# A change to a kernel

A Trainium2 kernel in raw Bass. Each change is traced through the code before it is run; then its result is given, and at the end why.

## The reference

~~~python
import numpy as np
import jax
import jax.numpy as jnp
def _softmax(x, axis=-1):
    return jax.nn.softmax(x, axis=axis)
def _gelu(x):
    return jax.nn.gelu(x, approximate=True)
def _silu(x):
    return jax.nn.silu(x)
def _sigmoid(x):
    return jax.nn.sigmoid(x)
def _layernorm(x, axis=-1, eps=1e-05):
    m = jnp.mean(x, axis=axis, keepdims=True)
    v = jnp.var(x, axis=axis, keepdims=True)
    return (x - m) / jnp.sqrt(v + eps)
def _scatter_add(tgt, idx, src, axis=0):
    return tgt.at[idx].add(src)
def _segment_sum(src, seg, n):
    return jax.ops.segment_sum(src, seg, n)
kernel_name = 'mk_gnn_resnorm_d1_gnn_r8_63f9d4'
def setup_inputs(seed: int=0):
    np.random.seed(seed)
    _w = jnp.asarray
    def _rec_inputs():
        import jax
        import jax.numpy as jnp
        _gk = jax.random.key(seed)
        x = -0.000202 + 1 * jax.random.normal(jax.random.fold_in(_gk, 1), (6250, 128), jnp.float32)
        src = jax.random.randint(jax.random.fold_in(_gk, 2), (100000,), 0, 6250, jnp.int32)
        dst = jax.random.randint(jax.random.fold_in(_gk, 3), (100000,), 0, 6250, jnp.int32)
        _o = jnp.argsort(dst, stable=True)
        src = src[_o]
        dst = dst[_o]
        edge_attr_128 = -8.16379e-05 + 0.999858 * jax.random.normal(jax.random.fold_in(_gk, 12), (100000, 128), jnp.float32)
        return (x, src, dst, edge_attr_128)
    x, src, dst, edge_attr_128 = _rec_inputs()
    def _L0_gnn_setup():
        import jax, jax.numpy as jnp
        import numpy as np
        N_NODES = 6250
        N_EDGES = 100000
        D_IN = 128
        N_HEADS = 8
        D_OUT = 16
        key = jax.random.key(seed)
        ks = jax.random.split(key, 10)
        HD = N_HEADS * D_OUT
        nfeat = jax.random.normal(ks[0], (N_NODES, D_IN), dtype=jnp.float32)
        efeat = jax.random.normal(ks[1], (N_EDGES, D_IN), dtype=jnp.float32)
        src = jax.random.randint(ks[2], (N_EDGES,), 0, N_NODES, dtype=jnp.int32)
        dst = jax.random.randint(ks[3], (N_EDGES,), 0, N_NODES, dtype=jnp.int32)
        W_fc = jax.random.normal(ks[4], (D_IN, HD), dtype=jnp.float32) * 0.05
        attn_l = jax.random.normal(ks[5], (N_HEADS, D_OUT), dtype=jnp.float32) * 0.05
        attn_r = jax.random.normal(ks[6], (N_HEADS, D_OUT), dtype=jnp.float32) * 0.05
        bias = jnp.zeros((HD,), dtype=jnp.float32)
        W_e = jax.random.normal(ks[7], (D_IN, HD), dtype=jnp.float32) * 0.05
        b_e = jnp.zeros((HD,), dtype=jnp.float32)
        return {'nfeat': nfeat, 'efeat': efeat, 'src': src, 'dst': dst, 'W_fc': W_fc, 'attn_l': attn_l, 'attn_r': attn_r, 'bias': bias, 'W_e': W_e, 'b_e': b_e}
    _L0_gnn_all = _L0_gnn_setup()
    _L0_gnn_in = {k: v for k, v in _L0_gnn_all.items() if k in ('W_fc', 'attn_l', 'attn_r', 'bias', 'W_e', 'b_e')}
    del _L0_gnn_all
    return {'x': x, 'src': src, 'dst': dst, 'edge_attr_128': edge_attr_128, 'L0_gnn_W_fc': _L0_gnn_in['W_fc'], 'L0_gnn_attn_l': _L0_gnn_in['attn_l'], 'L0_gnn_attn_r': _L0_gnn_in['attn_r'], 'L0_gnn_bias': _L0_gnn_in['bias'], 'L0_gnn_W_e': _L0_gnn_in['W_e'], 'L0_gnn_b_e': _L0_gnn_in['b_e']}
def reference(x, src, dst, edge_attr_128, L0_gnn_W_fc, L0_gnn_attn_l, L0_gnn_attn_r, L0_gnn_bias, L0_gnn_W_e, L0_gnn_b_e):
    import jax
    import jax.numpy as jnp
    def _L0_gnn_ref(nfeat, efeat, src, dst, W_fc, attn_l, attn_r, bias, W_e, b_e):
        import jax, jax.numpy as jnp
        import numpy as np
        N_NODES = 6250
        N_EDGES = 100000
        D_IN = 128
        N_HEADS = 8
        D_OUT = 16
        N = nfeat.shape[0]
        E = src.shape[0]
        H, D = attn_l.shape
        hf = nfeat @ W_fc
        h = hf.reshape(N, H, D)
        el = jnp.einsum('nhd,hd->nh', h, attn_l)
        er = jnp.einsum('nhd,hd->nh', h, attn_r)
        e = jax.nn.leaky_relu(el[src] + er[dst], negative_slope=0.2)
        m = jax.ops.segment_max(e, dst, num_segments=N)
        m = jnp.where(jnp.isfinite(m), m, jnp.zeros_like(m))
        ex = jnp.exp(e - m[dst])
        denom = jax.ops.segment_sum(ex, dst, num_segments=N)
        a = ex / denom[dst]
        agg = jax.ops.segment_sum(a[:, :, None] * h[src], dst, num_segments=N)
        gat = agg.reshape(N, H * D) + bias
        ones = jnp.ones((E,), dtype=nfeat.dtype)
        indeg = jax.ops.segment_sum(ones, dst, num_segments=N)
        sfeat = hf / (indeg + 1.0)[:, None]
        out = gat + sfeat
        ef = efeat @ W_e + b_e
        esum = jax.ops.segment_sum(ef, dst, num_segments=N)
        h_e = esum / jnp.maximum(indeg, 1.0)[:, None]
        return out + h_e
    x = _layernorm(x + _L0_gnn_ref(x, edge_attr_128, src, dst, L0_gnn_W_fc, L0_gnn_attn_l, L0_gnn_attn_r, L0_gnn_bias, L0_gnn_W_e, L0_gnn_b_e), axis=-1)
    return x
_drawn_inputs = setup_inputs
def setup_inputs(seed=0):
    import zlib
    import numpy as np
    out = dict(_drawn_inputs(seed))
    spreads = {'L0_gnn_bias': (0.0, 0.1), 'L0_gnn_b_e': (0.0, 0.1)}
    factors = {'L0_gnn_attn_l': 3.013, 'L0_gnn_attn_r': 8.0}
    for name, (base, spread) in spreads.items():
        noise = np.random.default_rng([zlib.crc32(name.encode()), seed]).standard_normal(out[name].shape)
        drawn = base * np.exp(spread * noise) if base else spread * noise
        out[name] = jnp.asarray(drawn.astype(out[name].dtype))
    for name, factor in factors.items():
        out[name] = (out[name] * factor).astype(out[name].dtype)
    return out
~~~

## The kernel

This version passes the check below. Parts that the changes do not touch are left out, as marked.

~~~python
import numpy as np
import concourse.bass as bass
from concourse import mybir
from contextlib import ExitStack
F32 = mybir.dt.float32
I32 = mybir.dt.int32
BF16 = mybir.dt.bfloat16
ENG = mybir.EngineType
ALU = mybir.AluOpType
ACT = mybir.ActivationFunctionType
AX = mybir.AxisListType
P = 128
BIG = float(2.0 ** 100)
BANK = 512
DEN_FLOOR = 1e-30
LN_EPS = 1e-5
SLOPE = 0.2
def top(v):
    return v.bitcast(BF16)[..., 1::2]
class Chain:
    def __init__(self, eng, sem, base):
        self.eng, self.sem, self.base, self.n = eng, sem, base, 0
    def done(self, ins):
        ins.then_inc(self.sem, 1)
        self.n += 1
    def after(self):
        self.eng.wait_ge(self.sem, self.base + self.n)
def gat_layer(nc, x, src, dst, ef, w_fc, attn_l, attn_r, bias, w_e, b_e, out):
    N, D = x.shape
    H, DH = attn_l.shape
    EPAD = src.shape[0]
    ET = EPAD // P
    NT = -(-N // P)
    TAIL = N - (NT - 1) * P
    MC = 16
    COLS = ET + NT + (-(ET + NT)) % MC
    NM = COLS // MC
    NB = -(-COLS // P)
    CP = NB * P
    KD = NT
    RING = 3
    Q = 4
    QC = MC // Q
    ONE, HF, EX, ROW = D, D + 1, 2 * D + 1, 2 * D + 1 + H
    RS = ROW + 1
    TW = D + H
    WC = D + 2 * H
    assert NM == 1 + RING * ((NM - 1) // RING) and MC * H == P
    XC = 4
    NXC = (NT - 1) // XC
    XR = 4
    assert NXC % XR == 0 and NXC * XC == NT - 1
    EB = 7
    NEB = NT // EB
    assert NEB * EB == NT
    with ExitStack() as ctx:
        def sb(name, shape, dt=F32):
            return ctx.enter_context(nc.sbuf_tensor(name, shape, dt))
        def sem(name):
            return ctx.enter_context(nc.semaphore(name))
        ctx.enter_context(nc.allow_non_contiguous_dma(reason="small tables, and one column of dst"))
        node_table = nc.dram_tensor("node_table", (N, TW), F32, kind="Internal").ap()
        tk_dram = nc.dram_tensor("tk_dram", (2, CP), I32, kind="Internal").ap()
        acc = sb("acc", [P, (NT + 1) * RS])
        rows = sb("rows", [P, RING, MC, RS])
        S = sb("S", [P, RING, MC, P])
        Sb = sb("Sb", [P, RING, MC, P], BF16)
        ST = sb("ST", [P, MC, P], BF16)
        er_tab = sb("er_tab", [P, (NT + 1) * H])
        er_rest = sb("er_rest", [P, 2, (NT + 1) * H])
        er3 = sb("er3", [P, (NT + 1) * 3 * H], BF16)
        ident_b = sb("ident_b", [P, P], BF16)
        ident = sb("ident", [P, P])
# ... lines 74 to 90 left out
        V = sb("V", [P, MC, 3, H + 1])
# ... lines 92 to 97 left out
        MH = MH3[:, 0, :, :]
# ... lines 99 to 109 left out
        we_sb = sb("we_sb", [P, D])
        attn_b = sb("attn_b", [P, 2, D])
        wa = sb("wa", [P, 2, D])
        bias_b = sb("bias_b", [P, D])
        be_b = sb("be_b", [P, D])
        def scratch(first, places, words):
            return (acc[:, first:first + places * XC * words].rearrange("p (h c d) -> p h c d", h=places, c=XC),
                    first + places * XC * words)
# ... lines 118 to 120 left out
        flat = rows[:, :, :, :].rearrange("p a b c -> p (a b c)")
        flat_S = S[:, :, :, :].rearrange("p a b c -> p (a b c)")
        W7 = NB * P
        def piece(n):
            return flat[:, MC * RS + n * W7:MC * RS + (n + 1) * W7]
        def piece_S(n, k=1):
            return flat_S[:, n * W7:(n + k) * W7]
# ... lines 128 to 149 left out
        def bank(name):
            return ctx.enter_context(nc.psum_tensor(name, [P, BANK], F32))
        ps_pair = ctx.enter_context(nc.psum_tensor("ps_pair", [P, 2 * BANK], F32))
        ps_main = [ps_pair[:, 0:BANK], ps_pair[:, BANK:2 * BANK]]
        ps_st = [bank("ps_st0"), bank("ps_st1")]
# ... lines 155 to 158 left out
        ps_proj = [ps_main, [ps_e, ps_t]]
# ... lines 160 to 163 left out
        s_w, s_bias, s_first = sem("s_w"), sem("s_bias"), sem("s_first")
# ... lines 165 to 177 left out
        s_idx, s_tick = sem("s_idx"), sem("s_tick")
# ... lines 179 to 188 left out
        s_mm, s_fl = sem("s_mm"), sem("s_fl")
        s_lx, s_ep = sem("s_lx"), sem("s_ep")
        s_es, s_est, s_estc, s_he, s_o, s_out = sem("s_es"), sem("s_est"), sem("s_estc"), sem("s_he"), sem("s_o"), sem("s_out")
        s_sq, s_var, s_std, s_rt = sem("s_sq"), sem("s_var"), sem("s_std"), sem("s_rt")
        block = ctx.enter_context(nc.Block())
        def fin(n):
            return flat[:, n * EB * D:(n + 1) * EB * D].rearrange("p (k d) -> p k d", d=D)
        x_f, hf_f, es_f, o_f, t_f = fin(0), fin(1), fin(2), fin(3), fin(4)
        esT_f = fin(5)
        sm = flat[:, 6 * EB * D:6 * EB * D + 128]
        def small(n):
            return sm[:, n * EB:(n + 1) * EB]
        den_f = flat[:, 6 * EB * D + 128:6 * EB * D + 128 + EB * H].rearrange("p (k h) -> p k h", h=H)
        rden_f = flat[:, 6 * EB * D + 256:6 * EB * D + 256 + EB * H].rearrange("p (k h) -> p k h", h=H)
        def columns(engine, table, m, n, most, pitch=MC):
            return nc.values_load_multi_w_load_instructions(
                table[0:1, bass.ds(m * pitch, n)], engines=(engine,), min_val=0, max_val=most,
                skip_runtime_bounds_check_because="the tables are counts that end at the shapes' numbers of tiles")[1]
        LOOPS = (NM - 2) // RING
        G16 = MC * 16
        @block.sync
        def _(sp):
# ... lines 211 to 214 left out
            sp.wait_ge(s_xz, 1)
            sp.dma_start(xin[0:TAIL, XR, 0, :], x[NXC * XC * P:N, :]).then_inc(s_x[XR], 16)
            sp.wait_ge(s_ti, 1)
            sp.dma_start(tk_dram[0, :].rearrange("(b p) -> p b", p=P), t_i[:, :]).then_inc(s_tk, 16)
# ... lines 219 to 230 left out
            sp.dma_start(bias_b[:, :], bias.partition_broadcast(P)).then_inc(s_bias, 16)
            sp.dma_start(be_b[:, :], b_e.partition_broadcast(P)).then_inc(s_bias, 16)
            sp.wait_ge(s_tkr, 32)
            def load_ef(m, r, first):
                ts = columns(ENG.SP, ttab, m, MC, ET - 1)
                for q in range(Q):
                    if not first:
                        sp.wait_ge(s_mm, (m - RING) * MC + (q + 1) * QC)
                    for c in range(q * QC, (q + 1) * QC):
                        sp.dma_start(rows[:, r, c, 0:D], ef[bass.ds(ts[c] * P, P), :]).then_inc(s_ef[r], 16)
            for m in range(RING + 1):
                if m == 1:
# ... lines 243 to 247 left out
            def load_fin(b, whole):
                for buf, table in ((x_f, x), (hf_f, node_table)):
                    if whole:
                        sp.dma_start(buf[:, :, :], table[bass.ds(b * (EB * P), EB * P), 0:D]
                                     .rearrange("(k p) d -> p k d", p=P)).then_inc(s_lx, 16)
                    else:
                        sp.dma_start(buf[:, 0:EB - 1, :], table[b * EB * P:(NT - 1) * P, 0:D]
                                     .rearrange("(k p) d -> p k d", p=P)).then_inc(s_lx, 16)
                        sp.dma_start(buf[0:TAIL, EB - 1, :], table[(NT - 1) * P:N, 0:D]).then_inc(s_lx, 16)
            sp.wait_ge(s_fl, COLS + 1)
            load_fin(0, True)
            def store_fin(b):
                sp.wait_ge(s_o, b + 1)
                sp.dma_start(out[bass.ds(b * (EB * P), EB * P), :].rearrange("(k p) d -> p k d", p=P),
                             o_f[:, :, :]).then_inc(s_out, 16)
            with sp.Fori(0, NEB - 2) as b:
                store_fin(b)
                load_fin(b + 1, True)
            store_fin(NEB - 2)
            load_fin(NEB - 1, False)
            sp.wait_ge(s_o, NEB)
            sp.dma_start(out[(NEB - 1) * EB * P:(NT - 1) * P, :].rearrange("(k p) d -> p k d", p=P),
                         o_f[:, 0:EB - 1, :]).then_inc(s_out, 16)
            sp.dma_start(out[(NT - 1) * P:N, :], o_f[0:TAIL, EB - 1, :]).then_inc(s_out, 16)
            sp.wait_ge(s_out, (NEB + 1) * 16)
        @block.gpsimd
        def _(pool):
            nc.gpsimd.memset(ident[:, :], 0.0).then_inc(s_id0, 1)
            pool.wait_ge(s_id0, 1)
            nc.gpsimd.affine_select(out=ident[:, :], in_=ident[:, :], compare_op=ALU.not_equal, fill=1.0, base=0,
                                    pattern=[[-1, P]], channel_multiplier=1).then_inc(s_id, 1)
            nc.gpsimd.iota(iota_row[:, :], [[1, P]], base=0, channel_multiplier=0,
                           allow_small_or_imprecise_dtypes=True).then_inc(s_iota, 1)
            nc.gpsimd.iota(tile_i[:, :], [[1, CP]], base=0, channel_multiplier=0).then_inc(s_iota, 1)
            nc.gpsimd.iota(sid_i[:, :], [[P, NB]], base=0, channel_multiplier=1).then_inc(s_iota, 1)
            pool.wait_ge(s_ti, 1)
            for table, into, s in ((src, scol_i, s_sg), (dst, dcol_i, s_dg)):
                for b in range(NB):
                    nc.gpsimd.indirect_dma_start(
                        out=into[:, b, :], out_offset=None, in_=table.rearrange("(t e) -> t e", e=P),
                        in_offset=bass.IndirectOffsetOnAxis(ap=t_i[:, b:b + 1], axis=0)).then_inc(s, 16)
            pool.wait_ge(s_ttc, 2)
            for h in range(XR):
                pool.wait_ge(s_tab[h], NXC // XR * 16)
            pool.wait_ge(s_tab[XR], 16)
            def gather(m, r, first):
                for q in range(Q):
                    if not first:
                        pool.wait_ge(s_mm, (m - RING) * MC + (q + 1) * QC)
                        pool.sem_inc(s_tick, 1)
                    if q == 0:
                        nc.gpsimd.tensor_copy(src_now[:, r, :], srcT[:, bass.ds(m * MC, MC)]).then_inc(s_idx, 1)
                        pool.wait_ge(s_idx, m + 1)
                        pool.sem_inc(s_tick, 1)
                    for c in range(q * QC, (q + 1) * QC):
                        nc.gpsimd.indirect_dma_start(
                            out=rows[:, r, c, HF:ROW], out_offset=None, in_=node_table[:, :],
                            in_offset=bass.IndirectOffsetOnAxis(ap=src_now[:, r, c:c + 1], axis=0)).then_inc(s_g[r], 16)
            for m in range(RING + 1):
                if m == 1:
                    pool.wait_ge(s_init, 1)
                gather(m, m % RING, m < RING)
            with pool.Fori(0, (NM - 1 - RING) // RING) as i:
                for j in range(RING):
                    gather(i * RING + (RING + 1 + j), (1 + j) % RING, False)
        @block.tensor
        def _(pe):
# ... lines 315 to 318 left out
            nc.tensor.matmul(ps_f[:, 0:ET // 2], ones_row[:, :], first_s[:, ET // 2:2 * (ET // 2)],
                             start=True, stop=True).then_inc(s_stbc, 1)
            pe.wait_ge(s_wcat, 1)
            def turn_x(c, h, tiles, loaded):
                pe.wait_ge(s_x[h], loaded)
                for a in range(tiles):
                    last = nc.tensor.transpose(ps_st[h % 2][:, a * P:(a + 1) * P], xin[:, h, a, :], ident[:, :])
                    last.then_inc(s_xt, 1)
            def project(c, h, tiles):
                pe.wait_ge(s_xtc, c + 1)
                for a in range(tiles):
# ... lines 330 to 345 left out
            def turn_table(table, banks):
                for j, bank_ in enumerate(banks):
                    blocks = range(j * 4, min(NB, j * 4 + 4))
                    for b in blocks:
                        last = nc.tensor.transpose(bank_[:, (b % 4) * P:(b % 4 + 1) * P], table[:, b, :], ident[:, :])
                    last.then_inc(s_tt, 1)
# ... lines 352 to 370 left out
            def exact(o, one_hot, parts):
                for s, part in enumerate(parts):
                    last = nc.tensor.matmul(o, one_hot, part, start=s == 0, stop=s == 2)
                return last
# ... lines 375 to 389 left out
            def sums(m, r, round_m):
                banks = columns(ENG.PE, btab, m, MC + 1, 1, MC + 1)
                pe.wait_ge(s_ef[r], round_m)
                pe.wait_ge(s_Sf, m + 1)
                pe.wait_ge(s_fl, m * MC + 1)
                with pe.If(banks[MC] < 1):
                    for c in range(MC):
                        if c % QC == 0:
                            pe.wait_ge(s_prod, m * Q + c // QC + 1)
                        if c == 0:
                            nc.tensor.matmul(ps_main[1][:, 0:ROW], zeros_b[:, :], Sb[:, r, 0:3, :]
                                             .rearrange("p c n -> p (c n)")[:, 0:ROW], start=True, stop=False,
                                             skip_group_check=True)
                            o = ps_main[0][:, 0:ROW]
                        else:
                            o = ps_pair[:, bass.ds(banks[c] * BANK, ROW)]
                        nc.tensor.matmul(o, S[:, r, c, :], rows[:, r, c, 0:ROW], start=c == 0, stop=True,
                                         skip_group_check=True).then_inc(s_mm, 1)
                with pe.Else():
                    for c in range(MC):
                        if c % QC == 0:
                            pe.wait_ge(s_prod, m * Q + c // QC + 1)
                        if c > 0:
                            pe.wait_ge(s_fl, m * MC + (c + 1))
                        nc.tensor.matmul(ps_main[0][:, 0:ROW], S[:, r, c, :], rows[:, r, c, 0:ROW],
                                         start=True, stop=True, skip_group_check=True).then_inc(s_mm, 1)
            def turn_el(m):
                pe.wait_ge(s_srep, m + 1)
                nc.tensor.transpose(start_t, start_rep[:, :, :].rearrange("p c h -> p (c h)"), ident[:, :])
                pe.wait_ge(s_elc, m + 1)
                nc.tensor.transpose(el_t, el_now[:, :, :].rearrange("p c h -> p (c h)"), ident[:, :]).then_inc(s_elt, 1)
            def turn_runs(m):
                pe.wait_ge(s_run, m + 1)
                nc.tensor.transpose(run_e, runmax[:, :], ident[:, :]).then_inc(s_rune, 1)
# ... lines 424 to 451 left out
            def slot(u, rn, rm, round_m, begin):
                if rm is not None:
                    sums(u - 1, rm, round_m)
                if begin:
                    turn_el(u + 1)
                maxima_to_edges(u)
                if begin:
                    turn_runs(u + 1)
                    turn_S(u + 1, rn)
                    maxima_to_nodes(u + 1, rn)
                    er_to_edges(u + 1)
# ... lines 463 to 473 left out
            sums(NM - 1, (NM - 1) % RING, ((NM - 1) // RING + 1) * G16)
            pe.wait_ge(s_bias, 48)
            def edge_part(b):
                pe.wait_ge(s_es, b + 1)
                for a in range(EB):
                    nc.tensor.transpose(ps_st[a // 4][:, (a % 4) * P:(a % 4 + 1) * P], es_f[:, a, :],
                                        ident[:, :]).then_inc(s_est, 1)
                pe.wait_ge(s_estc, 2 * b + 2)
                for a in range(EB):
                    nc.tensor.matmul(ps_main[a // 4][:, (a % 4) * P:(a % 4 + 1) * P], esT_f[:, a, :], we_sb[:, :],
                                     start=True, stop=True).then_inc(s_he, 1)
            with pe.Fori(0, NEB) as b:
                edge_part(b)
        @block.scalar
        def _(act):
            def load_x(c, h):
                act.dma_start(xin[:, h, :, :],
                              x[bass.ds(c * (XC * P), XC * P), :].rearrange("(k p) d -> p k d", p=P)).then_inc(s_x[h], 16)
            def turned(c, h, tiles):
                act.wait_ge(s_xt, c * XC + tiles)
                nc.scalar.activation(xT[:, h % 2, 0:tiles, :].rearrange("p k d -> p (k d)"),
                                     ps_st[h % 2][:, 0:tiles * P], ACT.Copy).then_inc(s_xtc, 1)
            def results(c, h, tiles, stored=None):
                for g in range(-(-tiles // 2)):
                    k = min(2, tiles - 2 * g)
                    if g == 0 and stored is not None:
                        act.wait_ge(s_tab[h], stored)
                    act.wait_ge(s_hf, c * XC + 2 * g + k)
                    v = ps_proj[h % 2][g][:, 0:k * WC].rearrange("p (k w) -> p k w", w=WC)
                    nc.scalar.activation(stage[:, h, 2 * g:2 * g + k, :], v[:, :, 0:TW], ACT.Copy).then_inc(s_er, 1)
# ... lines 504 to 525 left out
            def place_tables(n, table, banks):
                for j, bank_ in enumerate(banks):
                    w = min(CP, (j + 1) * BANK) - j * BANK
                    act.wait_ge(s_tt, n + j + 1)
                    nc.scalar.activation(table[:, j * BANK:j * BANK + w], bank_[:, 0:w], ACT.Copy).then_inc(s_ttc, 1)
# ... lines 531 to 550 left out
            def place_er(m):
                act.wait_ge(s_ere, m + 1)
                act.wait_ge(s_zd, m + 1)
                nc.scalar.activation(erS[:, :], er_e, ACT.Copy).then_inc(s_ers, 1)
            def stage_er(m):
                ks = columns(ENG.Activation, ktab, m, MC, KD)
                for c in range(MC):
                    nc.scalar.activation(er_now[:, c, :], er3[:, bass.ds(ks[c] * (3 * H), 3 * H)], ACT.Copy).then_inc(s_ern, 1)
            def take_el(m, r, round_g):
                act.wait_ge(s_g[r], round_g)
                nc.scalar.activation(el_now[:, :, :], rows[:, r, :, EX:ROW], ACT.Copy).then_inc(s_elc, 1)
                act.wait_ge(s_elt, m + 1)
                nc.scalar.activation(startS[:, :], start_t, ACT.Copy).then_inc(s_starts, 1)
            def weights(m, r):
                act.wait_ge(s_zd, m + 2)
                nc.scalar.activation(rows[:, r, :, EX:ROW], zd[:, :].rearrange("p (c h) -> p c h", h=H),
                                     ACT.Exp).then_inc(s_ex, 1)
            def widen(m, r):
                act.wait_ge(s_S, m + 1)
                nc.scalar.activation(S[:, r, :, :], Sb[:, r, :, :], ACT.Copy).then_inc(s_Sf, 1)
            def slot(u, r, rn, round_n, begin):
                if begin:
                    stage_er(u + 1)
                act.wait_ge(s_fd, u + 1)
                nc.scalar.activation(fac[:, :], fd[:, :], ACT.Exp).then_inc(s_fac, 1)
                if begin:
                    take_el(u + 1, rn, round_n)
                    place_ST(u + 1, 0)
                weights(u, r)
                if begin:
                    place_ST(u + 1, 1)
                    place_er(u + 1)
                    widen(u + 1, rn)
# ... lines 584 to 597 left out
            def last_stage(b):
                for a, tiles in ((0, 4), (1, EB - 4)):
                    act.wait_ge(s_est, b * EB + (4 if a == 0 else EB))
                    nc.scalar.activation(esT_f[:, 4 * a:4 * a + tiles, :].rearrange("p k d -> p (k d)"),
                                         ps_st[a][:, 0:tiles * P], ACT.Copy).then_inc(s_estc, 1)
                act.wait_ge(s_sq, b + 1)
                nc.scalar.activation(t_f[:, :, :], o_f[:, :, :], ACT.Square).then_inc(s_var, 1)
                act.wait_ge(s_std, b + 1)
                nc.scalar.activation(small(7), small(6), ACT.Sqrt).then_inc(s_rt, 1)
            with act.Fori(0, NEB) as b:
                last_stage(b)
        @block.vector
        def _(dve):
# ... lines 611 to 617 left out
            nc.vector.tensor_reduce(w_sb[:, D:WC].rearrange("p (a h) -> p a h", h=H),
                                    wa[:, :, :].rearrange("p a (h d) -> p a h d", d=DH),
                                    AX.X, ALU.add).then_inc(s_wcat, 1)
            dve.wait_ge(s_first, 16)
            dve.wait_ge(s_iota, 3)
# ... lines 623 to 707 left out
            def masks(m):
                cols = bass.ds(m * MC, MC)
                for rep_, table in ((kf_rep, kmask[:, 1, cols]), (kb_rep, kmask[:, 2, cols])):
                    nc.vector.tensor_scalar(rep_[:, :, :], table.unsqueeze(1).to_broadcast([P, H, MC]), 1.0, None,
                                            ALU.mult).then_inc(s_prep, 1)
            def starts(m):
                nc.vector.tensor_scalar(start_rep[:, :, :], startT[:, bass.ds(m * MC, MC)].unsqueeze(2)
                                        .to_broadcast([P, MC, H]), 1.0, None, ALU.mult).then_inc(s_srep, 1)
            def build(m, r):
                cols = bass.ds(m * MC, MC)
                nc.vector.tensor_tensor(Sb[:, r, :, :], iota_row[:, :].unsqueeze(1).to_broadcast([P, MC, P]),
                                        dlocT[:, cols].unsqueeze(2).to_broadcast([P, MC, P]),
                                        ALU.is_equal).then_inc(s_S, 1)
            def add_in(m, ks):
                def add(k, bank_):
                    a = acc[:, bass.ds(k * RS, ROW)]
                    return nc.vector.tensor_tensor(a, a, ps_main[bank_][:, 0:ROW], ALU.add)
                with dve.If(ks[MC - 1] - ks[0] < 2):
                    dve.wait_ge(s_mm, m * MC + MC)
                    add(ks[0], 0).then_inc(s_fl, MC // 2)
                    dve.wait_ge(s_fl, m * MC + (MC // 2 + 1))
                    add(ks[MC - 1], 1).then_inc(s_fl, MC // 2)
                with dve.Else():
                    for c in range(MC):
                        dve.wait_ge(s_mm, m * MC + (c + 1))
                        dve.wait_ge(s_fl, m * MC + (c + 1))
                        add(ks[c], 0).then_inc(s_fl, 1)
            def run_maxima(m):
                dve.wait_ge(s_starts, m + 1)
                nc.vector.tensor_tensor_scan(runmax[:, :], startS[:, :], el_t, -BIG, ALU.add, ALU.max).then_inc(s_run, 1)
            PARTS = 3
            SOFT = 17
# ... lines 740 to 848 left out
            add_in(NM - 1, columns(ENG.DVE, ktab, NM - 1, MC, KD))
            dve.wait_ge(s_fl, COLS + 1)
            EP = 20
            def rows_of(v):
                return v.unsqueeze(2).to_broadcast([P, EB, D])
            def batch(b, loaded):
                ep = Chain(dve, s_ep, b * EP)
                A = acc[:, bass.ds(b * (EB * RS), EB * RS)].rearrange("p (k w) -> p k w", w=RS)
                cnt = A[:, :, ONE:ONE + 1].rearrange("p k o -> p (k o)")
                ep.done(nc.vector.tensor_scalar(den_f, A[:, :, EX:ROW], DEN_FLOOR, None, ALU.max))
                ep.done(nc.vector.tensor_scalar(small(0), cnt, 1.0, None, ALU.max))
                ep.done(nc.vector.tensor_scalar(small(1), cnt, 1.0, None, ALU.add))
                ep.done(nc.vector.tensor_scalar(small(2), cnt, 1.0, None, ALU.min))
                ep.after()
                ep.done(nc.vector.reciprocal(rden_f, den_f))
                ep.done(nc.vector.reciprocal(small(3), small(0)))
                ep.done(nc.vector.reciprocal(small(4), small(1)))
                ep.after()
                nc.vector.tensor_tensor(es_f, A[:, :, 0:D], rows_of(small(3)), ALU.mult).then_inc(s_es, 1)
                ep.done(nc.vector.tensor_tensor(o_f.rearrange("p k (h d) -> p k h d", d=DH),
                                                A[:, :, HF:EX].rearrange("p k (h d) -> p k h d", d=DH),
                                                rden_f.unsqueeze(3).to_broadcast([P, EB, H, DH]), ALU.mult))
                dve.wait_ge(s_lx, loaded)
                ep.done(nc.vector.tensor_tensor(t_f, hf_f, rows_of(small(4)), ALU.mult))
                for other in (t_f, x_f, bias_b[:, :].unsqueeze(1).to_broadcast([P, EB, D])):
                    ep.after()
                    ep.done(nc.vector.tensor_tensor(o_f, o_f, other, ALU.add))
                ep.done(nc.vector.tensor_tensor(t_f, be_b[:, :].unsqueeze(1).to_broadcast([P, EB, D]),
                                                rows_of(small(2)), ALU.mult))
                ep.after()
                ep.done(nc.vector.tensor_tensor(o_f, o_f, t_f, ALU.add))
                dve.wait_ge(s_he, b * EB + EB)
                ep.after()
                for a, tiles in ((0, 4), (1, EB - 4)):
                    v = o_f[:, 4 * a:4 * a + tiles, :]
                    ep.done(nc.vector.tensor_tensor(v, v, ps_main[a][:, 0:tiles * P].rearrange("p (k d) -> p k d", d=D), ALU.add))
                ep.after()
                ep.done(nc.vector.tensor_reduce(small(5), o_f, AX.X, ALU.add))
                ep.after()
                ep.done(nc.vector.tensor_scalar(small(8), small(5), -1.0 / D, None, ALU.mult))
                ep.after()
                nc.vector.tensor_tensor(o_f, o_f, rows_of(small(8)), ALU.add).then_inc(s_sq, 1)
                dve.wait_ge(s_var, b + 1)
                ep.done(nc.vector.tensor_reduce(small(5), t_f, AX.X, ALU.add))
                ep.after()
                nc.vector.tensor_scalar(small(6), small(5), 1.0 / D, LN_EPS, ALU.mult, ALU.add).then_inc(s_std, 1)
                dve.wait_ge(s_rt, b + 1)
                ep.done(nc.vector.reciprocal(small(8), small(7)))
                ep.after()
                dve.wait_ge(s_sq, b + 1)
                nc.vector.tensor_tensor(o_f, o_f, rows_of(small(8)), ALU.mult).then_inc(s_o, 1)
                assert ep.n == EP, ep.n
            with dve.Fori(0, NEB - 1) as b:
                batch(b, b * 32 + 32)
                dve.wait_ge(s_out, b * 16 + 16)
            batch(NEB - 1, (NEB - 1) * 32 + 64)
def kernel(x, src, dst, edge_attr_128, L0_gnn_W_fc, L0_gnn_attn_l, L0_gnn_attn_r, L0_gnn_bias, L0_gnn_W_e, L0_gnn_b_e):
    import concourse.bacc as bacc
    from concourse.bass_utils import run_bass_kernel_spmd
    n, e = x.shape[0], src.shape[0]
    pad = -e % P
    past = -(-n // P) * P - 1
    arrays = {
        "x": x,
        "src": np.pad(np.asarray(src), (0, pad)),
        "dst": np.pad(np.asarray(dst), (0, pad), constant_values=past),
        "edge_attr": np.pad(np.asarray(edge_attr_128), ((0, pad), (0, 0))),
        "w_fc": L0_gnn_W_fc, "attn_l": L0_gnn_attn_l, "attn_r": L0_gnn_attn_r, "bias": L0_gnn_bias,
        "w_e": L0_gnn_W_e, "b_e": L0_gnn_b_e,
    }
    arrays = {k: np.ascontiguousarray(v) for k, v in arrays.items()}
    nc = bacc.Bacc("TRN2", target_bir_lowering=False, num_devices=1)
    args = [nc.dram_tensor(k, v.shape, mybir.dt.from_np(v.dtype), kind="ExternalInput").ap() for k, v in arrays.items()]
    out = nc.dram_tensor("out", x.shape, F32, kind="ExternalOutput").ap()
    gat_layer(nc, *args, out)
    return run_bass_kernel_spmd(nc, [arrays], core_ids=[0]).results[0]["out"]
~~~

## The check

Each version is built for the chip and then run in the instruction-level simulator with its race detector on. The run must end, and the outputs must be finite and agree with the reference within bounds. A version can fail by a data race, a semaphore race, a deadlock, NaN or inf, wrong values, a read of memory that it has not written, or a refusal by the build. The simulator fills memory that was never written with NaN and refuses most reads of bytes that still belong to an earlier tile. The race detector takes semaphore waits and drains, with what follows from them, as order. Queue order serves between TensorE's matmuls and transposes, except in the row-tile case below; on another engine it does not order a compute instruction's write after an earlier compute instruction's read, whatever the distance. It also counts as data races, when nothing orders them, two engines on one PSUM bank and 32-partition quadrant, reads included; two matmuls from different row tiles of one tiling mode into one bank and quadrant; and two Pool instructions in which different Q7 cores both read or both write the same 16 partitions, the cores being counted from each operand's start partition. A wait on an engine's compute instruction covers its earlier compute instructions. Most reads of SBUF or PSUM bytes last written under another tensor's name are refused, padding included.

## Change 1, to the kernel above

~~~diff
--- before.py
+++ after.py
@@ -187,19 +187,29 @@
         s_fd, s_fac, s_zd, s_ex, s_prod = sem("s_fd"), sem("s_fac"), sem("s_zd"), sem("s_ex"), sem("s_prod")
         s_soft, s_parts = sem("s_soft"), sem("s_parts")
         s_mm, s_fl = sem("s_mm"), sem("s_fl")
-        s_lx, s_ep = sem("s_lx"), sem("s_ep")
-        s_es, s_est, s_estc, s_he, s_o, s_out = sem("s_es"), sem("s_est"), sem("s_estc"), sem("s_he"), sem("s_o"), sem("s_out")
-        s_sq, s_var, s_std, s_rt = sem("s_sq"), sem("s_var"), sem("s_std"), sem("s_rt")
+        s_lx, s_ep = [sem("s_lx0"), sem("s_lx1")], sem("s_ep")
+        s_es, s_est, s_estc, s_he = sem("s_es"), sem("s_est"), sem("s_estc"), sem("s_he")
+        s_sc, s_be, s_t, s_added, s_o = sem("s_sc"), sem("s_be"), sem("s_t"), sem("s_added"), sem("s_o")
+        s_std, s_rt = sem("s_std"), sem("s_rt")
+        s_mean, s_sq, s_fin, s_tick2 = sem("s_mean"), sem("s_sq"), sem("s_fin"), sem("s_tick2")
+        s_out = [sem("s_out0"), sem("s_out1")]
         block = ctx.enter_context(nc.Block())
-        def fin(n):
-            return flat[:, n * EB * D:(n + 1) * EB * D].rearrange("p (k d) -> p k d", d=D)
-        x_f, hf_f, es_f, o_f, t_f = fin(0), fin(1), fin(2), fin(3), fin(4)
-        esT_f = fin(5)
-        sm = flat[:, 6 * EB * D:6 * EB * D + 128]
-        def small(n):
-            return sm[:, n * EB:(n + 1) * EB]
-        den_f = flat[:, 6 * EB * D + 128:6 * EB * D + 128 + EB * H].rearrange("p (k h) -> p k h", h=H)
-        rden_f = flat[:, 6 * EB * D + 256:6 * EB * D + 256 + EB * H].rearrange("p (k h) -> p k h", h=H)
+        def pairs(place):
+            a = flat[:, place * MC * RS:place * MC * RS + 4 * EB * D].rearrange("p (n k d) -> p n k d", n=4, d=D)
+            return a[:, 0:2, :, :], a[:, 2:4, :, :]
+        es_f, esT_f = pairs(0)
+        x_f, hf_f = pairs(1)
+        t_f, o_f = pairs(2)
+        def table_S(n, words):
+            return flat_S[:, n * BANK:n * BANK + words]
+        den_f = table_S(0, NT * H).rearrange("p (k h) -> p k h", h=H)
+        rden_f = table_S(1, NT * H)
+        deg_f = table_S(2, NT * 2).rearrange("p (k c) -> p k c", c=2)
+        node_f = table_S(3, NT * 3)
+        sc_f = table_S(4, 2 * EB * 3).rearrange("p (n k c) -> p n k c", n=2, c=3)
+        stat_f = table_S(5, 2 * 7 * EB).rearrange("p (n s k) -> p n s k", n=2, s=7)
+        junk_f = flat_S[:, 6 * BANK:6 * BANK + EB * D].rearrange("p (k d) -> p k d", d=D)
+        SUM, NMEAN, SSQ, VAR, STD, RSTD, NMR = range(7)
         def columns(engine, table, m, n, most, pitch=MC):
             return nc.values_load_multi_w_load_instructions(
                 table[0:1, bass.ds(m * pitch, n)], engines=(engine,), min_val=0, max_val=most,
@@ -245,31 +255,38 @@
             with sp.Fori(0, (NM - 1 - RING) // RING) as i:
                 for j in range(RING):
                     load_ef(i * RING + (RING + 1 + j), (1 + j) % RING, False)
-            def load_fin(b, whole):
+            def load_fin(b, h, whole):
                 for buf, table in ((x_f, x), (hf_f, node_table)):
                     if whole:
-                        sp.dma_start(buf[:, :, :], table[bass.ds(b * (EB * P), EB * P), 0:D]
-                                     .rearrange("(k p) d -> p k d", p=P)).then_inc(s_lx, 16)
+                        sp.dma_start(buf[:, h, :, :], table[bass.ds(b * (EB * P), EB * P), 0:D]
+                                     .rearrange("(k p) d -> p k d", p=P)).then_inc(s_lx[h], 16)
                     else:
-                        sp.dma_start(buf[:, 0:EB - 1, :], table[b * EB * P:(NT - 1) * P, 0:D]
-                                     .rearrange("(k p) d -> p k d", p=P)).then_inc(s_lx, 16)
-                        sp.dma_start(buf[0:TAIL, EB - 1, :], table[(NT - 1) * P:N, 0:D]).then_inc(s_lx, 16)
-            sp.wait_ge(s_fl, COLS + 1)
-            load_fin(0, True)
-            def store_fin(b):
+                        sp.dma_start(buf[:, h, 0:EB - 1, :], table[b * EB * P:(NT - 1) * P, 0:D]
+                                     .rearrange("(k p) d -> p k d", p=P)).then_inc(s_lx[h], 16)
+                        sp.dma_start(buf[0:TAIL, h, EB - 1, :], table[(NT - 1) * P:N, 0:D]).then_inc(s_lx[h], 16)
+            def store_fin(b, h):
                 sp.wait_ge(s_o, b + 1)
                 sp.dma_start(out[bass.ds(b * (EB * P), EB * P), :].rearrange("(k p) d -> p k d", p=P),
-                             o_f[:, :, :]).then_inc(s_out, 16)
-            with sp.Fori(0, NEB - 2) as b:
-                store_fin(b)
-                load_fin(b + 1, True)
-            store_fin(NEB - 2)
-            load_fin(NEB - 1, False)
+                             o_f[:, h, :, :]).then_inc(s_out[h], 16)
+            def turn_round(b, h, whole):
+                sp.wait_ge(s_he, b + 1)
+                sp.wait_ge(s_added, b * 2 + 2)
+                load_fin(b + 2, h, whole)
+                store_fin(b, h)
+            sp.wait_ge(s_mm, (NM - 2) * MC)
+            load_fin(0, 0, True)
+            load_fin(1, 1, True)
+            with sp.Fori(0, (NEB - 3) // 2) as i:
+                for h in range(2):
+                    turn_round(i * 2 + h, h, True)
+            turn_round(NEB - 3, 0, False)
+            store_fin(NEB - 2, 1)
             sp.wait_ge(s_o, NEB)
             sp.dma_start(out[(NEB - 1) * EB * P:(NT - 1) * P, :].rearrange("(k p) d -> p k d", p=P),
-                         o_f[:, 0:EB - 1, :]).then_inc(s_out, 16)
-            sp.dma_start(out[(NT - 1) * P:N, :], o_f[0:TAIL, EB - 1, :]).then_inc(s_out, 16)
-            sp.wait_ge(s_out, (NEB + 1) * 16)
+                         o_f[:, 0, 0:EB - 1, :]).then_inc(s_out[0], 16)
+            sp.dma_start(out[(NT - 1) * P:N, :], o_f[0:TAIL, 0, EB - 1, :]).then_inc(s_out[0], 16)
+            sp.wait_ge(s_out[0], (NEB + 1) // 2 * 16 + 16)
+            sp.wait_ge(s_out[1], NEB // 2 * 16)
         @block.gpsimd
         def _(pool):
             nc.gpsimd.memset(ident[:, :], 0.0).then_inc(s_id0, 1)
@@ -310,6 +327,24 @@
             with pool.Fori(0, (NM - 1 - RING) // RING) as i:
                 for j in range(RING):
                     gather(i * RING + (RING + 1 + j), (1 + j) % RING, False)
+            def biases(b, h, first):
+                pool.wait_ge(s_sc, b + 1)
+                if not first:
+                    pool.wait_ge(s_he, b - 1)
+                pool.sem_inc(s_tick, 1)
+                nc.gpsimd.tensor_tensor(t_f[:, h, :, :], be_b[:, :].unsqueeze(1).to_broadcast([P, EB, D]),
+                                        sc_f[:, h, :, 2:3].to_broadcast([P, EB, D]), ALU.mult).then_inc(s_be, 1)
+                pool.wait_ge(s_be, b + 1)
+                pool.sem_inc(s_tick, 1)
+                nc.gpsimd.tensor_tensor(t_f[:, h, :, :], t_f[:, h, :, :], bias_b[:, :].unsqueeze(1)
+                                        .to_broadcast([P, EB, D]), ALU.add).then_inc(s_t, 1)
+            pool.wait_ge(s_bias, 48)
+            for b in range(2):
+                biases(b, b, True)
+            with pool.Fori(1, (NEB - 1) // 2) as i:
+                for h in range(2):
+                    biases(i * 2 + h, h, False)
+            biases(NEB - 1, 0, False)
         @block.tensor
         def _(pe):
             pe.wait_ge(s_id, 1)
@@ -473,17 +508,32 @@
                 slot(u, (u + 1) % RING, (u - 1) % RING, ((u - 1) // RING + 1) * G16, u + 1 < NM)
             sums(NM - 1, (NM - 1) % RING, ((NM - 1) // RING + 1) * G16)
             pe.wait_ge(s_bias, 48)
-            def edge_part(b):
+            def edge_part(b, h, loaded, first):
                 pe.wait_ge(s_es, b + 1)
-                for a in range(EB):
-                    nc.tensor.transpose(ps_st[a // 4][:, (a % 4) * P:(a % 4 + 1) * P], es_f[:, a, :],
-                                        ident[:, :]).then_inc(s_est, 1)
-                pe.wait_ge(s_estc, 2 * b + 2)
-                for a in range(EB):
-                    nc.tensor.matmul(ps_main[a // 4][:, (a % 4) * P:(a % 4 + 1) * P], esT_f[:, a, :], we_sb[:, :],
-                                     start=True, stop=True).then_inc(s_he, 1)
-            with pe.Fori(0, NEB) as b:
-                edge_part(b)
+                for k in range(EB):
+                    last = nc.tensor.transpose(ps_st[k // 4][:, (k % 4) * P:(k % 4 + 1) * P], es_f[:, h, k, :], ident[:, :])
+                    if k % 4 == 3 or k == EB - 1:
+                        last.then_inc(s_est, 1)
+                pe.wait_ge(s_t, b + 1)
+                pe.wait_ge(s_lx[h], loaded)
+                if not first:
+                    pe.wait_ge(s_added, b * 2 - 2)
+                def part(k):
+                    return ps_proj[h][k // 4][:, (k % 4) * P:(k % 4 + 1) * P]
+                for k in range(EB):
+                    nc.tensor.matmul(part(k), ident[:, :], x_f[:, h, k, :], start=True, stop=False, skip_group_check=True)
+                    nc.tensor.matmul(part(k), ident[:, :], t_f[:, h, k, :], start=False, stop=False, skip_group_check=True)
+                pe.wait_ge(s_estc, b * 2 + 2)
+                for k in range(EB):
+                    last = nc.tensor.matmul(part(k), esT_f[:, h, k, :], we_sb[:, :], start=False, stop=True,
+                                            skip_group_check=True)
+                last.then_inc(s_he, 1)
+            for b in range(2):
+                edge_part(b, b, 32, True)
+            with pe.Fori(1, (NEB - 1) // 2) as i:
+                for h in range(2):
+                    edge_part(i * 2 + h, h, i * 32 + 32, False)
+            edge_part(NEB - 1, 0, NEB // 2 * 32 + 64, False)
         @block.scalar
         def _(act):
             def load_x(c, h):
@@ -595,17 +645,45 @@
                          i * G16 + (1 + (2 + j) // RING) * G16, True)
             for u in range(LOOPS * RING + 1, NM):
                 slot(u, u % RING, (u + 1) % RING, ((u + 1) // RING + 1) * G16, u + 1 < NM)
-            def last_stage(b):
+            def mean_edges(b, h):
+                act.wait_ge(s_sc, b + 1)
+                act.sem_inc(s_tick2, 1)
+                for k in range(EB):
+                    last = nc.scalar.activation(es_f[:, h, k, :], acc[:, bass.ds(b * (EB * RS) + k * RS, D)], ACT.Identity,
+                                                scale=sc_f[:, h, k, 0:1])
+                last.then_inc(s_es, 1)
+            def turned_edges(b, h):
                 for a, tiles in ((0, 4), (1, EB - 4)):
-                    act.wait_ge(s_est, b * EB + (4 if a == 0 else EB))
-                    nc.scalar.activation(esT_f[:, 4 * a:4 * a + tiles, :].rearrange("p k d -> p (k d)"),
+                    act.wait_ge(s_est, b * 2 + (a + 1))
+                    nc.scalar.activation(esT_f[:, h, 4 * a:4 * a + tiles, :].rearrange("p k d -> p (k d)"),
                                          ps_st[a][:, 0:tiles * P], ACT.Copy).then_inc(s_estc, 1)
-                act.wait_ge(s_sq, b + 1)
-                nc.scalar.activation(t_f[:, :, :], o_f[:, :, :], ACT.Square).then_inc(s_var, 1)
+            def norm(b, h):
+                act.wait_ge(s_mean, b + 1)
+                for k in range(EB):
+                    last = nc.scalar.activation(junk_f[:, k, :], o_f[:, h, k, :], ACT.Square,
+                                                bias=stat_f[:, h, NMEAN, k:k + 1], accum_out=stat_f[:, h, SSQ, k:k + 1])
+                last.then_inc(s_sq, 1)
                 act.wait_ge(s_std, b + 1)
-                nc.scalar.activation(small(7), small(6), ACT.Sqrt).then_inc(s_rt, 1)
-            with act.Fori(0, NEB) as b:
-                last_stage(b)
+                nc.scalar.activation(stat_f[:, h, STD, :], stat_f[:, h, VAR, :], ACT.Sqrt).then_inc(s_rt, 1)
+                act.wait_ge(s_fin, b + 1)
+                for k in range(EB):
+                    last = nc.scalar.activation(o_f[:, h, k, :], o_f[:, h, k, :], ACT.Identity,
+                                                bias=stat_f[:, h, NMR, k:k + 1], scale=stat_f[:, h, RSTD, k:k + 1])
+                last.then_inc(s_o, 1)
+            def finish(b, h):
+                mean_edges(b + 1, 1 - h)
+                turned_edges(b + 1, 1 - h)
+                norm(b, h)
+            def root_tables():
+                nc.scalar.activation(er_rest[0:1, 0, 0:1], ident[0:1, 0:1], ACT.Sqrt)
+            root_tables()
+            mean_edges(0, 0)
+            turned_edges(0, 0)
+            with act.Fori(0, (NEB - 1) // 2) as i:
+                root_tables()
+                for h in range(2):
+                    finish(i * 2 + h, h)
+            norm(NEB - 1, 0)
         @block.vector
         def _(dve):
             pre = Chain(dve, s_pre, 0)
@@ -848,60 +926,72 @@
                 slot(u, u % RING, (u + 2) % RING, True, u + 1 < NM, u + 2 < NM)
             add_in(NM - 1, columns(ENG.DVE, ktab, NM - 1, MC, KD))
             dve.wait_ge(s_fl, COLS + 1)
-            EP = 20
-            def rows_of(v):
-                return v.unsqueeze(2).to_broadcast([P, EB, D])
-            def batch(b, loaded):
-                ep = Chain(dve, s_ep, b * EP)
-                A = acc[:, bass.ds(b * (EB * RS), EB * RS)].rearrange("p (k w) -> p k w", w=RS)
-                cnt = A[:, :, ONE:ONE + 1].rearrange("p k o -> p (k o)")
-                ep.done(nc.vector.tensor_scalar(den_f, A[:, :, EX:ROW], DEN_FLOOR, None, ALU.max))
-                ep.done(nc.vector.tensor_scalar(small(0), cnt, 1.0, None, ALU.max))
-                ep.done(nc.vector.tensor_scalar(small(1), cnt, 1.0, None, ALU.add))
-                ep.done(nc.vector.tensor_scalar(small(2), cnt, 1.0, None, ALU.min))
+            FIRST, EP = 6 + 1 + EB, 1 + 1 + EB + 1
+            ep = Chain(dve, s_ep, 0)
+            A = acc[:, 0:NT * RS].rearrange("p (k w) -> p k w", w=RS)
+            cnt = A[:, :, ONE:ONE + 1]
+            node_v = node_f.rearrange("p (k c) -> p k c", c=3)
+            ep.done(nc.vector.tensor_scalar(deg_f[:, :, 0:1], cnt, 1.0, None, ALU.max))
+            ep.done(nc.vector.tensor_scalar(deg_f[:, :, 1:2], cnt, 1.0, None, ALU.add))
+            ep.done(nc.vector.tensor_scalar(node_v[:, :, 2:3], cnt, 1.0, None, ALU.min))
+            ep.after()
+            ep.done(nc.vector.reciprocal(node_v[:, :, 0:2], deg_f))
+            ep.after()
+            def scalars(b, h):
+                nc.vector.tensor_scalar(sc_f[:, h, :, :].rearrange("p k c -> p (k c)"),
+                                        node_f[:, bass.ds(b * (EB * 3), EB * 3)], 1.0, None, ALU.mult).then_inc(s_sc, 1)
+            def attended(ep, b, h, loaded, stored):
+                if stored is not None:
+                    dve.wait_ge(s_out[h], stored)
+                src_sums = acc[:, bass.ds(b * (EB * RS), EB * RS)].rearrange("p (k w) -> p k w", w=RS)[:, :, HF:EX]
+                ep.done(nc.vector.tensor_tensor(
+                    o_f[:, h, :, :].rearrange("p k (h d) -> p k h d", d=DH), src_sums.rearrange("p k (h d) -> p k h d", d=DH),
+                    rden_f[:, bass.ds(b * (EB * H), EB * H)].rearrange("p (k h) -> p k h", h=H).unsqueeze(3)
+                    .to_broadcast([P, EB, H, DH]), ALU.mult))
                 ep.after()
-                ep.done(nc.vector.reciprocal(rden_f, den_f))
-                ep.done(nc.vector.reciprocal(small(3), small(0)))
-                ep.done(nc.vector.reciprocal(small(4), small(1)))
-                ep.after()
-                nc.vector.tensor_tensor(es_f, A[:, :, 0:D], rows_of(small(3)), ALU.mult).then_inc(s_es, 1)
-                ep.done(nc.vector.tensor_tensor(o_f.rearrange("p k (h d) -> p k h d", d=DH),
-                                                A[:, :, HF:EX].rearrange("p k (h d) -> p k h d", d=DH),
-                                                rden_f.unsqueeze(3).to_broadcast([P, EB, H, DH]), ALU.mult))
-                dve.wait_ge(s_lx, loaded)
-                ep.done(nc.vector.tensor_tensor(t_f, hf_f, rows_of(small(4)), ALU.mult))
-                for other in (t_f, x_f, bias_b[:, :].unsqueeze(1).to_broadcast([P, EB, D])):
-                    ep.after()
-                    ep.done(nc.vector.tensor_tensor(o_f, o_f, other, ALU.add))
-                ep.done(nc.vector.tensor_tensor(t_f, be_b[:, :].unsqueeze(1).to_broadcast([P, EB, D]),
-                                                rows_of(small(2)), ALU.mult))
-                ep.after()
-                ep.done(nc.vector.tensor_tensor(o_f, o_f, t_f, ALU.add))
-                dve.wait_ge(s_he, b * EB + EB)
+                dve.wait_ge(s_lx[h], loaded)
+                dve.wait_ge(s_sc, b + 1)
+                for k in range(EB):
+                    ep.done(nc.vector.scalar_tensor_tensor(out=o_f[:, h, k, :], in0=hf_f[:, h, k, :],
+                                                           scalar=sc_f[:, h, k, 1:2], in1=o_f[:, h, k, :],
+                                                           op0=ALU.mult, op1=ALU.add))
+            def batch(b, h, loaded, stored, more):
+                ep = Chain(dve, s_ep, b * EP + FIRST)
+                st = stat_f[:, h, :, :]
+                if more:
+                    scalars(b + 1, 1 - h)
+                dve.wait_ge(s_he, b + 1)
                 ep.after()
                 for a, tiles in ((0, 4), (1, EB - 4)):
-                    v = o_f[:, 4 * a:4 * a + tiles, :]
-                    ep.done(nc.vector.tensor_tensor(v, v, ps_main[a][:, 0:tiles * P].rearrange("p (k d) -> p k d", d=D), ALU.add))
+                    v = o_f[:, h, 4 * a:4 * a + tiles, :]
+                    nc.vector.tensor_tensor(v, v, ps_proj[h][a][:, 0:tiles * P].rearrange("p (k d) -> p k d", d=D),
+                                            ALU.add).then_inc(s_added, 1)
+                dve.wait_ge(s_added, b * 2 + 2)
+                ep.done(nc.vector.tensor_reduce(st[:, SUM, :], o_f[:, h, :, :], AX.X, ALU.add))
                 ep.after()
-                ep.done(nc.vector.tensor_reduce(small(5), o_f, AX.X, ALU.add))
+                nc.vector.tensor_scalar(st[:, NMEAN, :], st[:, SUM, :], -1.0 / D, None, ALU.mult).then_inc(s_mean, 1)
+                if more:
+                    attended(ep, b + 1, 1 - h, loaded, stored)
+                dve.wait_ge(s_sq, b + 1)
+                nc.vector.tensor_scalar(st[:, VAR, :], st[:, SSQ, :], 1.0 / D, LN_EPS, ALU.mult, ALU.add).then_inc(s_std, 1)
+                dve.wait_ge(s_rt, b + 1)
+                ep.done(nc.vector.reciprocal(st[:, RSTD, :], st[:, STD, :]))
                 ep.after()
-                ep.done(nc.vector.tensor_scalar(small(8), small(5), -1.0 / D, None, ALU.mult))
-                ep.after()
-                nc.vector.tensor_tensor(o_f, o_f, rows_of(small(8)), ALU.add).then_inc(s_sq, 1)
-                dve.wait_ge(s_var, b + 1)
-                ep.done(nc.vector.tensor_reduce(small(5), t_f, AX.X, ALU.add))
-                ep.after()
-                nc.vector.tensor_scalar(small(6), small(5), 1.0 / D, LN_EPS, ALU.mult, ALU.add).then_inc(s_std, 1)
-                dve.wait_ge(s_rt, b + 1)
-                ep.done(nc.vector.reciprocal(small(8), small(7)))
-                ep.after()
-                dve.wait_ge(s_sq, b + 1)
-                nc.vector.tensor_tensor(o_f, o_f, rows_of(small(8)), ALU.mult).then_inc(s_o, 1)
-                assert ep.n == EP, ep.n
-            with dve.Fori(0, NEB - 1) as b:
-                batch(b, b * 32 + 32)
-                dve.wait_ge(s_out, b * 16 + 16)
-            batch(NEB - 1, (NEB - 1) * 32 + 64)
+                nc.vector.tensor_tensor(st[:, NMR, :], st[:, NMEAN, :], st[:, RSTD, :], ALU.mult).then_inc(s_fin, 1)
+                assert ep.n == (EP if more else 2), ep.n
+            scalars(0, 0)
+            ep.done(nc.vector.tensor_scalar(den_f, A[:, :, EX:ROW], DEN_FLOOR, None, ALU.max))
+            ep.after()
+            ep.done(nc.vector.reciprocal(rden_f, den_f.rearrange("p k h -> p (k h)")))
+            ep.after()
+            attended(ep, 0, 0, 32, None)
+            assert ep.n == FIRST, ep.n
+            batch(0, 0, 32, None, True)
+            with dve.Fori(0, (NEB - 3) // 2) as i:
+                for h in range(2):
+                    batch(i * 2 + (1 + h), 1 - h, i * 32 + 64, i * 16 + 16, True)
+            batch(NEB - 2, 1, NEB // 2 * 32 + 64, NEB // 2 * 16, True)
+            batch(NEB - 1, 0, None, None, False)
 def kernel(x, src, dst, edge_attr_128, L0_gnn_W_fc, L0_gnn_attn_l, L0_gnn_attn_r, L0_gnn_bias, L0_gnn_W_e, L0_gnn_b_e):
     import concourse.bacc as bacc
     from concourse.bass_utils import run_bass_kernel_spmd
~~~

### Trace

1. The diff, hunk by hunk.
 - Names: `s_lx` and `s_out` become pairs. `es_f`/`esT_f`, `x_f`/`hf_f` and `t_f`/`o_f` become double-buffered views of `rows` places 0, 1 and 2. The small tables move into `S`.
 - SP: loads for batches 0 and 1 start at `s_mm >= (NM-2)*MC`, then `turn_round` alternates halves.
 - Pool: new `biases`, writing `t_f`.
 - PE: transposes to `ps_st`; x, t and edge products accumulate in `ps_proj[h]`.
 - ACT: `mean_edges`, `turned_edges`, `norm`, `root_tables`.
 - DVE: whole-table preparation, `scalars`, `attended`, a new `batch`.

2. Sizes. ET=782, NT=49, COLS=832, NM=52, ROW=265, RS=266, EB=NEB=7, TAIL=106. One `rows` place has 16*266=4256 words and a pair of views takes 4*896=3584, so each stays in its place. In `S` the highest word is 6*512+896=3968 of 6144. NT*H=392, 2*49, 3*49, 42 and 98 words all fit in 512. Closed.

3. Does the early load hit live rows? `sp.wait_ge(s_mm, (NM - 2) * MC)` waits for 800, the matmuls of m=0..49. Place 1 last serves m=49, since 50%3=2 and 51%3=0. Its ACT weights and products precede those matmuls through `s_prod`. The `node_table` stores precede Pool's gathers through `s_tab`, then ACT through `s_g`. Places 0 and 2 and the `S` tables are written after DVE's `s_fl >= COLS + 1`, directly or through `s_sc`. No overlap.

4. SP counts. The Fori has 2 trips, giving b=0..3 and loads 2..5. `turn_round(4,0,False)` loads batch 6, then batch 5 is stored. `s_lx[0]` goes 32, 64, 96, then +64=160; `s_lx[1]` reaches 96. PE waits for 32; 64 and 96 at i=1,2; and last 3*32+64=160. DVE's batch(1) waits for load 64 and store 16, batch(3) for 96 and 32, batch(5) for 160 and 48. The final stores give `s_out[0]`=48+32=80 and `s_out[1]`=48, exactly as waited. Each reload follows `s_he` and `s_added`, so the earlier `s_lx` waits are over.

5. Can the ring of waits lock? In ACT's finish(b), `mean_edges(b+1)` needs `s_sc` b+2, which DVE issues at the head of batch(b). PE edge_part(b+1) needs `s_added` 2b, from batch b-1. Pool needs `s_he` b-1. Store b-1 needs `norm(b-1)`, whose `s_fin` comes from batch(b-1). Every dependency points back, so no cycle.

6. Chain counts. Preparation gives 3+1, then den 1 and rden 1, then `attended` 1+7: 14=FIRST. A batch gives 1+8+1=10=EP, and the last gives 2. The asserts hold.

7. ACT buffers. `mean_edges(b+2)` rewrites `es_f[h]` after `turned_edges(b)` waited for PE's transposes. `esT_f[h]` is rewritten after the b+2 transposes, which PE issued behind the b matmuls. `ps_st` is refilled only after `s_es`, behind ACT's previous reads. In `norm`, the in-place write waits for `s_fin`, which follows `s_sq`; DVE's NMEAN read is covered by `s_sq`, itself behind `s_mean`. The other writes to `er_rest` depend on left-out lines; the printed lines do not show a conflict.

8. Pool and `sc_f`. `biases` writes t_f after `s_sc` and, from b=2, `s_he` b-1; the second, in-place op waits for `s_be`. DVE rewrites `sc_f[h]` for b+2 in batch(b+1), after `s_he` b+1 and `s_sq` b+1, which cover Pool's and ACT's reads. All operands are SBUF, legal for Pool.

9. Uninitialised tail? `x_f[TAIL:, 0, 6, :]` keeps batch 4's finite rows, so zero entries of the identity do not bring NaN into the product. Closed.

10. PSUM banks between engines. DVE reads `ps_proj[h]` after `s_he`. PE meanwhile works on `ps_proj[1-h]`, other banks, and returns after `s_added` b*2-2. No bank conflict.

11. PSUM contents inside one bank. `part(k)` puts k=0..3 in bank 0 of the half and k=4..6 in bank 1. The first loop issues, per k, `part(k), ident, x_f ... start=True` then `ident, t_f ... start=False`. Only after the whole loop does the second issue `esT_f ... start=False, stop=True`. Can four such groups be open together in one bank?
 The Trainium skill's "PSUM — Partial Sum Buffer" says a first-in-group matmul clears the written bits of the whole 2 KiB bank in the quadrants it writes, data kept, and that a later non-first matmul overwrites where the bit is clear.
 By hand, bank 0, batch 0:
 - k=0: the x matmul sets bits for columns 0..127; t accumulates, giving x+t.
 - k=1: `start=True` clears the whole bank, columns 0..127 included, then sets 128..255.
 - k=2 clears those, and k=3 clears k=2's. At the loop's end only columns 384..511 have their bits set.
 - Edge product k=0: bits clear, so it overwrites x+t. k=1 and k=2 likewise. k=3 accumulates properly.
 In bank 1, k=4 and k=5 are overwritten and k=6 is right.

12. Does anything restore the lost term? `skip_group_check=True` changes no flag. In `batch`, DVE adds only `ps_proj[h][a]` to `o_f`; `attended` supplies attention and hf/(indeg+1), not x, bias or b_e. So five tiles of every seven lack x, of spread about 1, before layernorm. Normalisation cannot hide a missing random residual.

13. Contrast with `sums`: there `start=c == 0` plus one zero matmul opens each bank once, and later columns use the same region with set bits. The old `edge_part` closed each product in a single matmul. Neither held several partial groups in one bank across another group's start.

14. Forecast. Orderings, counts and bounds close in the printed lines. The lost written bits are certain on every schedule, because TensorE issues those matmuls in that fixed order. The stale data is overwritten with finite products, so no NaN arises. The expected result is a finished run with finite values far from the reference.

Verdict before the run: it gives wrong values (chance of passing: 3 in 100).

### Result

The version gave wrong values.

~~~text
output 0 (6250, 128): relative error 1.067e+00 (under 2e-2 is asked for); farthest at (3351, 126): -2.0019171237945557 for 3.987457036972046
~~~

## Trying a fix

Step 11 found this fault. The message's relative error 1.067e+00 fits the overwritten x+t terms in five tiles of seven. Its row 3351 is in node tile 26, batch 3, k=5, one of the tiles named there; `start=True` belongs only on each bank's first product.

~~~diff
--- before.py
+++ after.py
@@ -522,5 +522,5 @@
                     return ps_proj[h][k // 4][:, (k % 4) * P:(k % 4 + 1) * P]
                 for k in range(EB):
-                    nc.tensor.matmul(part(k), ident[:, :], x_f[:, h, k, :], start=True, stop=False, skip_group_check=True)
+                    nc.tensor.matmul(part(k), ident[:, :], x_f[:, h, k, :], start=k % 4 == 0, stop=False, skip_group_check=True)
                     nc.tensor.matmul(part(k), ident[:, :], t_f[:, h, k, :], start=False, stop=False, skip_group_check=True)
                 pe.wait_ge(s_estc, b * 2 + 2)
~~~

At k=0 and k=4 the start clears a whole bank over all four quadrants. The other x products find clear bits in disjoint columns and overwrite, then t and the edge product add. The old bits and data do not matter. No wait, count or buffer changes. The remaining risk is a second numerical slip, or a left-out detail of the banks, hidden so far by the large error. Chance of passing: 93 in 100.

The patched version passed the check.

The run confirms that opening each bank once, at k=0 and k=4, restores the sums, and that no second fault shows in the check; the patched version was not run on a chip. The patch cures the fault. It gives up nothing: the x and `t_f` products are still issued before the wait on `s_estc`, and no wait is added. The printed lines show no other place with this slip.

## Why change 1 failed

The rule that decides is the Trainium skill's PSUM page: a first matmul clears the written bits of the whole 2 KiB bank in the quadrants it writes, and a later non-first matmul overwrites where the bit is clear.

Before the change each tile's product was a single matmul with nothing to be added to it in PSUM later, so a neighbour's clearing took only bits that nothing needed any more. The page records the clearing as measured on trn2, with no error raised, so a chip would give wrong numbers too (not run).

The trace in hindsight. The forecast was right, and by the real cause. Step 11 decided it, with the bit state worked out per k; step 12 showed that nothing else supplies x or the biases, and its count of five lost tiles in seven recounts correctly. Steps 3, 4 and 6 hold when recounted: `s_mm` 800, `s_lx` 160 and 96, `s_out` 80 and 48, FIRST=14, EP=10. Step 7 left `er_rest` to left-out lines. The patched version changes only this flag, so the orderings argued in steps 3 to 10 also passed the check there.

To carry over. When single-matmul results sharing a PSUM bank become sums completed in a later loop, follow the written bits tile by tile: each `start=True` clears the whole bank in its quadrants, so only the first matmul issued there may carry it while sums are open.
